# A change to a kernel

A Trainium2 kernel in raw Bass. Each change is traced through the code before it is run; then its result is given, and at the end why.

## The inputs

From the reference program:

~~~python
kernel_name = 'mk_dlrm_tower_d1_rec_r8_03b613'
~~~

The reference program's inputs, by name, type and shape:

~~~text
r_dense_proj: float32 [2048, 128]
ids: int32 [2048, 26]
tbl_0: float32 [12500, 128]
tbl_1: float32 [12500, 128]
tbl_2: float32 [125000, 128]
tbl_3: float32 [1000, 128]
tbl_4: float32 [12500, 128]
tbl_5: float32 [12500, 128]
tbl_6: float32 [12500, 128]
tbl_7: float32 [1250, 128]
tbl_8: float32 [12500, 128]
tbl_9: float32 [1250, 128]
tbl_10: float32 [1250, 128]
tbl_11: float32 [12500, 128]
tbl_12: float32 [1000, 128]
tbl_13: float32 [1000, 128]
tbl_14: float32 [1000, 128]
tbl_15: float32 [1250, 128]
tbl_16: float32 [1000, 128]
tbl_17: float32 [1000, 128]
tbl_18: float32 [1000, 128]
tbl_19: float32 [1000, 128]
tbl_20: float32 [1000, 128]
tbl_21: float32 [1250, 128]
tbl_22: float32 [1250, 128]
tbl_23: float32 [1250, 128]
tbl_24: float32 [12500, 128]
tbl_25: float32 [1250, 128]
W_top1: float32 [607, 512]
b_top1: float32 [512]
W_top2: float32 [512, 256]
b_top2: float32 [256]
W_top3: float32 [256, 1]
~~~

## The kernel

This version passes the check below.

~~~python
import concourse.bass as bass
from concourse import mybir
from contextlib import ExitStack
P = 128
TABLE_ROWS = [12500, 12500, 125000, 1000, 12500, 12500, 12500, 1250, 12500, 1250, 1250, 12500, 1000,
              1000, 1000, 1250, 1000, 1000, 1000, 1000, 1000, 1250, 1250, 1250, 12500, 1250]
BATCH, D, H1, H2 = 2048, 128, 512, 256
FEATURES = len(TABLE_ROWS)
VECS = FEATURES + 1
TILES = BATCH // P
PAIRS = TILES // 2
COLS = 2 * P
SELECTED = [4, 13, 14, 15, 17, 18, 19, 20]
SELECT_ROWS = 1000
CHUNKS = 8
SEL_P = SELECT_ROWS // CHUNKS
NSEL = len(SELECTED)
RAW_SLOTS = 6
BANKS_SEL = NSEL // 2
SEL_STEPS = BANKS_SEL * CHUNKS
GROUPS = [(1, 1, 3), (5, 1, 4), (9, 1, 4), (22, 1, 4), (16, 5, 3)]
NGROUPS = len(GROUPS)
SLOT_OF_GROUP = [sum(n for _, _, n in GROUPS[:g]) for g in range(NGROUPS)]
NGATHER = sum(n for _, _, n in GROUPS)
N_PER = VECS - 1
RECTANGLES = [[(0, 8, 11, 27)],
              [(8, 17, 17, 27), (0, 4, 4, 11), (0, 3, 1, 4)],
              [(17, 22, 22, 27), (8, 12, 12, 17), (4, 8, 8, 11), (4, 7, 5, 8), (8, 11, 9, 12),
               (12, 16, 13, 17), (17, 21, 18, 22), (22, 26, 23, 27)]]
PLACED = []
CHUNK_SIZES = []
for _k, _rectangles in enumerate(RECTANGLES):
    _row = 0
    for _n0, _n1, _m0, _m1 in _rectangles:
        PLACED.append((_k, _row, (_n0, _n1, _m0, _m1)))
        _row += (_n1 - _n0) * (_m1 - _m0)
    CHUNK_SIZES.append(_row)
NPAIRCHUNKS = len(CHUNK_SIZES)
PACKS = 16 * len(PLACED)
HC1, HC2 = H1 // P, H2 // P
GRAM_ROWS = 16
STEPS = ["select0", "group00", "select1", "group01", "select2", "hidden1_0", "group02", "select3", "hidden1_1",
         "group03", "group04", "hidden1_2", "products00", "hidden1_3", "products01", "group10", "hidden2_0",
         "group11", "hidden2_1", "group12", "group13", "group14", "out0", "out1", "products10", "products11"]
NEXT_ONEHOT = "hidden1_3"
MBANKS = 4
USES = []
for _step in STEPS:
    if _step.startswith("select"):
        USES += [f"table{2 * int(_step[-1]) + h}" for h in range(2)]
    elif _step[:5] not in ("group", "produ"):
        USES.append(_step)
MLP_USES = HC1 + HC2 + 2
TILE_USES = HC1 + HC2 + 1
def pair_row(n, m):
    return D + n * N_PER - n * (n - 1) // 2 + (m - n - 1)
def weight_rows():
    for k, row, (n0, n1, m0, m1) in PLACED:
        for n in range(n0, n1):
            m = max(m0, n + 1)
            yield k, row + (n - n0) * (m1 - m0) + (m - m0), pair_row(n, m), m1 - m
def dlrm_tower(nc, dense, ids, tables, w1, b1, w2, b2, w3, ids_scratch, out):
    f32, f32r, f16, i32 = mybir.dt.float32, mybir.dt.float32r, mybir.dt.float16, mybir.dt.int32
    ALU = mybir.AluOpType
    ACT = mybir.ActivationFunctionType
    ctx = ExitStack()
    with ctx:
        def sb(name, shape, dt=f32):
            return ctx.enter_context(nc.sbuf_tensor(name, shape, dt))
        def bank(name):
            return ctx.enter_context(nc.psum_tensor(name, [P, 512], f32))
        def sem(name):
            return ctx.enter_context(nc.semaphore(name))
        ident = sb("ident", [P, P])
        row_number_i = sb("row_number_i", [P, CHUNKS], i32)
        row_number = sb("row_number", [P, CHUNKS])
        ids_all = sb("ids_all", [P, TILES, FEATURES], i32)
        ids_sel = sb("ids_sel", [P, TILES, NSEL])
        ids_sel_t = sb("ids_sel_t", [TILES * NSEL, P], f16)
        ids_spread = sb("ids_spread", [P, 2, NSEL, P], f16)
        gather_ids = sb("gather_ids", [P, 2, FEATURES], i32)
        gathered = sb("gathered", [P, 2, NGATHER, D])
        dense_t = sb("dense_t", [P, BATCH])
        table_hi = sb("table_hi", [P, NSEL, CHUNKS * D], f32r)
        table_lo = sb("table_lo", [P, NSEL, CHUNKS * D], f32r)
        onehot = sb("onehot", [P, CHUNKS, 2, COLS], f32r)
        vecs = sb("vecs", [P, COLS, VECS])
        dense_rows = vecs[:, :, :].rearrange("p b n -> p (b n)")[:, 0:TILES * D].rearrange("p (t d) -> p t d", d=D)
        products_all = sb("products", [P, 2, N_PER, P])
        products = products_all[0:N_PER, :, :, :]
        table_raw = products_all[:, :, :, :].rearrange("p s m b -> p (s m b)")[:, 0:RAW_SLOTS * CHUNKS * D] \
            .rearrange("p (k d) -> p k d", k=RAW_SLOTS)
        packed = sb("packed", [P, NPAIRCHUNKS, COLS])
        w1_dense = sb("w1_dense", [P, H1])
        w1_tail = sb("w1_tail", [P, H1])
        w1_pairs = sb("w1_pairs", [P, NPAIRCHUNKS, H1])
        w2_sb = sb("w2_sb", [P, HC1, H2])
        small_rows = sb("small_rows", [HC1 + 2 * HC2, P])
        small = sb("small", [P, HC1 + 2 * HC2])
        hidden1 = sb("hidden1", [P, HC1, COLS])
        hidden2 = sb("hidden2", [P, HC2, COLS])
        y = sb("y", [P, TILES])
        bank_t = [bank(f"bank_t{k}") for k in range(2)]
        bank_g = [bank(f"bank_g{k}") for k in range(2)]
        bank_m = [bank(f"bank_m{k}") for k in range(MBANKS)]
        s_ident0, s_ident, s_iota, s_consts = sem("s_ident0"), sem("s_ident"), sem("s_iota"), sem("s_consts")
        s_ids, s_dense, s_small = sem("s_ids"), sem("s_dense"), sem("s_small")
        s_raw = [sem(f"s_raw{k}") for k in range(RAW_SLOTS)]
        s_w1d, s_w = sem("s_w1d"), sem("s_w")
        s_ids_f = sem("s_ids_f")
        s_ids_t, s_scratch = sem("s_ids_t"), sem("s_scratch")
        s_zero = sem("s_zero")
        s_setup = sem("s_setup")
        s_setup_act = sem("s_setup_act")
        s_hi, s_lo = sem("s_hi"), sem("s_lo")
        s_w1sum = sem("s_w1sum")
        s_refill = sem("s_refill")
        s_gids = sem("s_gids")
        s_gath = [[sem(f"s_gath{s}_{g}") for g in range(NGROUPS)] for s in range(2)]
        s_spread = sem("s_spread")
        s_onehot = sem("s_onehot")
        s_sel = sem("s_sel")
        s_t = sem("s_t")
        s_t_act, s_t_dve = sem("s_t_act"), sem("s_t_dve")
        s_g = sem("s_g")
        s_g_act, s_g_dve = sem("s_g_act"), sem("s_g_dve")
        s_pack = [sem(f"s_pack{s}") for s in range(2)]
        s_pack_last = [[sem(f"s_pack_last{s}_{k}") for k in range(NPAIRCHUNKS)] for s in range(2)]
        s_mlp = sem("s_mlp")
        s_m_act = sem("s_m_act")
        s_out = sem("s_out")
        block = ctx.enter_context(nc.Block())
        def use_of(i, what):
            if isinstance(i, int) and i == 0:
                return int(what[-1])
            return i * len(USES) + (USES.index(what) - MLP_USES)
        def bank_of(i, what):
            first = isinstance(i, int) and i == 0
            return bank_m[(int(what[-1]) if first else USES.index(what)) % MBANKS]
        LAST_USE = len(USES) * PAIRS - MLP_USES
        def cols_of(s):
            return slice(s * P, (s + 1) * P)
        @block.sync
        def _(sp):
            sp.dma_start(ids_all[:, :, :], ids.rearrange("(p t) f -> p t f", t=TILES)).then_inc(s_ids, 16)
            def load_table(k):
                src = tables[SELECTED[k] - 1].rearrange("(p c) d -> p (c d)", c=CHUNKS)
                if k >= RAW_SLOTS:
                    sp.wait_ge(s_hi, k - RAW_SLOTS + 1)
                    sp.wait_ge(s_lo, k - RAW_SLOTS + 1)
                lead = SEL_P // 16 * 16
                sp.dma_start(table_raw[0:lead, k % RAW_SLOTS, :], src[0:lead, :]).then_inc(s_raw[k % RAW_SLOTS], 16)
                sp.dma_start(table_raw[lead:SEL_P, k % RAW_SLOTS, :], src[lead:SEL_P, :]).then_inc(s_raw[k % RAW_SLOTS], 16)
            def load_spread(i):
                if isinstance(i, int):
                    src = ids_scratch[i * 2 * NSEL:(i + 1) * 2 * NSEL, :]
                else:
                    src = ids_scratch[bass.ds(i * (2 * NSEL), 2 * NSEL), :]
                sp.dma_start(ids_spread[:, :, :, :].rearrange("p s k b -> p (s k b)"),
                             src.rearrange("(a r) b -> a (r b)", a=1).to_broadcast([P, COLS * NSEL])) \
                    .then_inc(s_spread, 16)
            for k in range(2):
                load_table(k)
            sp.wait_ge(s_ids_t, 1)
            sp.dma_start(ids_scratch[:, :], ids_sel_t[:, :]).then_inc(s_scratch, 16)
            sp.wait_ge(s_scratch, 16)
            load_spread(0)
            for k in range(2, NSEL):
                load_table(k)
            sp.dma_start(w1_dense[:, :], w1[0:D, :]).then_inc(s_w1d, 16)
            sp.dma_start(w1_tail[:, :], w1[D + VECS * N_PER // 2:, :]).then_inc(s_w1d, 16)
            sp.dma_start(w2_sb[:, :, :], w2.rearrange("(k p) n -> p k n", p=P)).then_inc(s_w, 16)
            sp.wait_ge(s_zero, 1)
            for k, row, at, count in weight_rows():
                sp.dma_start(w1_pairs[row:row + count, k, :], w1[at:at + count, :]).then_inc(s_w, 16)
            def pack(i, s, first, last):
                t = i * 2 + s
                if not first and s == 0:
                    sp.wait_ge(s_mlp, i * MLP_USES + (HC1 - MLP_USES))
                sp.wait_ge(s_g_act, t * 2 + 2)
                sp.wait_ge(s_g_dve, t * 2 + 2)
                for k, row, (n0, n1, m0, m1) in PLACED:
                    sp.dma_start(packed[row:row + (n1 - n0) * (m1 - m0), k, cols_of(s)],
                                 products[n0:n1, s, m0 - 1:m1 - 1, :]) \
                        .then_inc(s_pack_last[s][k] if last else s_pack[s], 16)
            def iteration(i, first, last):
                if not last:
                    sp.wait_ge(s_onehot, i * SEL_STEPS + SEL_STEPS)
                    load_spread(i + 1)
                for s in range(2):
                    pack(i, s, first, last)
            iteration(0, True, False)
            with sp.Fori(1, PAIRS - 1) as i:
                iteration(i, False, False)
            iteration(PAIRS - 1, False, True)
            sp.wait_ge(s_m_act, LAST_USE + 2 * TILE_USES)
            sp.dma_start(out.rearrange("(p t) o -> p (t o)", t=TILES), y[:, :]).then_inc(s_out, 16)
            sp.wait_ge(s_out, 16)
        @block.gpsimd
        def _(pool):
            pool.memset(ident[:, :], 0.0).then_inc(s_ident0, 1)
            pool.iota(row_number_i[:, :], pattern=[[1, CHUNKS]], base=0, channel_multiplier=CHUNKS).then_inc(s_iota, 1)
            pool.wait_ge(s_ident0, 1)
            pool.affine_select(out=ident[:, :], in_=ident[:, :], compare_op=ALU.not_equal, fill=1.0,
                               base=0, pattern=[[-1, P]], channel_multiplier=1).then_inc(s_ident, 1)
            pool.wait_ge(s_ids, 16)
            pool.tensor_copy(gather_ids[:, 0, :], ids_all[:, 0, :]).then_inc(s_gids, 1)
            def gather_tile(i, s, first, last):
                t = i * 2 + s
                pool.wait_ge(s_gids, t + 1)
                for g, (n0, step, count) in enumerate(GROUPS):
                    if not first:
                        pool.wait_ge(s_t, t * NGROUPS + (g + 1 - 2 * NGROUPS))
                        pool.sem_inc(s_refill, 1)
                    for j in range(count):
                        f = n0 + j * step - 1
                        pool.indirect_dma_start(
                            out=gathered[:, s, SLOT_OF_GROUP[g] + j, :], out_offset=None, in_=tables[f][:, :],
                            in_offset=bass.IndirectOffsetOnAxis(ap=gather_ids[:, s, f:f + 1], axis=0),
                            bounds_check=TABLE_ROWS[f] - 1, oob_is_err=False).then_inc(s_gath[s][g], 16)
                    if g == 1 and not (last and s == 1):
                        if not (first and s == 0):
                            for h in range(NGROUPS):
                                pool.wait_ge(s_gath[1 - s][h], (i + s) * (16 * GROUPS[h][2]))
                        pool.wait_ge(s_ids, 16)
                        nxt = ids_all[:, t + 1, :] if first or last else \
                            ids_all[:, bass.ds(t + 1, 1), :].rearrange("p a f -> p (a f)")
                        pool.tensor_copy(gather_ids[:, 1 - s, :], nxt).then_inc(s_gids, 1)
            def gather_pair(i, first, last):
                for s in range(2):
                    gather_tile(i, s, first, last)
            gather_pair(0, True, False)
            with pool.Fori(1, PAIRS - 1) as i:
                gather_pair(i, False, False)
            gather_pair(PAIRS - 1, False, True)
        @block.tensor
        def _(pe):
            def setup_round(r, parts):
                if r >= 2:
                    pe.wait_ge(s_setup_act, r - 1)
                for dst, src, idn in parts:
                    last = nc.tensor.transpose(dst, src, idn)
                last.then_inc(s_setup, 1)
            pe.wait_ge(s_ident, 1)
            pe.wait_ge(s_ids_f, 1)
            setup_round(0, [(bank_t[0][:, 0:P], ids_sel[:, :, :].rearrange("p t k -> p (t k)"), ident[:, :])])
            pe.wait_ge(s_dense, 16)
            for r in range(1, 5):
                setup_round(r, [(bank_t[r % 2][:, q * P:(q + 1) * P], dense_rows[:, 4 * (r - 1) + q, :], ident[:, :])
                                for q in range(4)])
            pe.wait_ge(s_small, 48)
            ns = HC1 + 2 * HC2
            setup_round(5, [(bank_t[1][:, 0:ns], small_rows[:, :], ident[0:ns, 0:ns])])
            def select(i, q, first):
                for h in range(2):
                    if not first or 2 * q + h >= MBANKS:
                        pe.wait_ge(s_m_act, use_of(i, f"table{2 * q + h}") - (MBANKS - 1))
                if first:
                    pe.wait_ge(s_hi, 2 * q + 2)
                    pe.wait_ge(s_lo, 2 * q + 2)
                for c in range(CHUNKS):
                    pe.wait_ge(s_onehot, i * SEL_STEPS + (q * CHUNKS + c + 1))
                    for h in range(2):
                        for part in (table_hi, table_lo):
                            last = nc.tensor.matmul(bank_of(i, f"table{2 * q + h}")[:, 0:COLS],
                                                    part[0:SEL_P, 2 * q + h, c * D:(c + 1) * D],
                                                    onehot[0:SEL_P, c, h, :],
                                                    start=part is table_hi and c == 0,
                                                    stop=part is table_lo and c == CHUNKS - 1)
                    last.then_inc(s_sel, 1)
            def hidden1_part(c, dst, dense_cols, cols):
                nc.tensor.matmul(dst, w1_dense[:, c * P:(c + 1) * P], dense_cols, start=True, stop=False)
                for k, rows in enumerate(CHUNK_SIZES):
                    last = nc.tensor.matmul(dst, w1_pairs[0:rows, k, c * P:(c + 1) * P], packed[0:rows, k, cols],
                                            start=False, stop=k == NPAIRCHUNKS - 1)
                last.then_inc(s_mlp, 1)
            def hidden2_part(c, dst, cols, stored):
                for k in range(HC1):
                    if c == 0:
                        pe.wait_ge(s_m_act, stored(k))
                    last = nc.tensor.matmul(dst, w2_sb[:, k, c * P:(c + 1) * P], hidden1[:, k, cols],
                                            start=k == 0, stop=k == HC1 - 1)
                last.then_inc(s_mlp, 1)
            def out_part(s, dst):
                for k in range(HC2):
                    col = HC1 + HC2 + k
                    last = nc.tensor.matmul(dst, hidden2[:, k, cols_of(s)], small[:, col:col + 1],
                                            start=k == 0, stop=k == HC2 - 1)
                last.then_inc(s_mlp, 1)
            def tower_step(i, what):
                use = use_of(i, what)
                kind, c = what[:-1], int(what[-1])
                dst = bank_of(i, what)
                if what == "hidden1_0":
                    for s in range(2):
                        pe.wait_ge(s_pack[s], i * PACKS)
                if what == "out0":
                    pe.wait_ge(s_m_act, use_of(i, "hidden2_1") + 1)
                else:
                    pe.wait_ge(s_m_act, use - (MBANKS - 1))
                if kind == "hidden1_":
                    if isinstance(i, int):
                        dense_cols = dense_t[:, (i - 1) * COLS:i * COLS]
                    else:
                        dense_cols = dense_t[:, bass.ds(i * COLS - COLS, COLS)]
                    hidden1_part(c, dst[:, 0:COLS], dense_cols, slice(0, COLS))
                elif kind == "hidden2_":
                    hidden2_part(c, dst[:, 0:COLS], slice(0, COLS), lambda k: use_of(i, f"hidden1_{k}") + 1)
                else:
                    out_part(c, dst[:, 0:1])
            def last_tower(s):
                use = LAST_USE + s * TILE_USES
                t = TILES - 2 + s
                banks = [bank_m[(use + j) % MBANKS] for j in range(TILE_USES)]
                for c in range(HC1):
                    pe.wait_ge(s_m_act, use + c - (MBANKS - 1))
                    nc.tensor.matmul(banks[c][:, 0:P], w1_dense[:, c * P:(c + 1) * P],
                                     dense_t[:, t * P:(t + 1) * P], start=True, stop=False)
                for k, rows in enumerate(CHUNK_SIZES):
                    pe.wait_ge(s_pack_last[s][k], 16 * len(RECTANGLES[k]))
                    for c in range(HC1):
                        last = nc.tensor.matmul(banks[c][:, 0:P], w1_pairs[0:rows, k, c * P:(c + 1) * P],
                                                packed[0:rows, k, cols_of(s)], start=False,
                                                stop=k == NPAIRCHUNKS - 1)
                        if k == NPAIRCHUNKS - 1:
                            last.then_inc(s_mlp, 1)
                for c in range(HC2):
                    hidden2_part(c, banks[HC1 + c][:, 0:P], cols_of(s), lambda k: use + max(k, c) + 1)
                pe.wait_ge(s_m_act, use + HC1 + HC2)
                out_part(s, banks[HC1 + HC2][:, 0:1])
            def transpose_group(i, s, g, first):
                count = GROUPS[g][2]
                u = s * NGROUPS + g
                if first and u < 2:
                    pe.wait_ge(s_setup_act, 5 + u)
                else:
                    pe.wait_ge((s_t_act, s_t_dve)[u % 2], i * NGROUPS + u // 2)
                pe.wait_ge(s_gath[s][g], i * (16 * count) + 16 * count)
                for j in range(count):
                    last = nc.tensor.transpose(bank_t[u % 2][:, j * P:(j + 1) * P],
                                               gathered[:, s, SLOT_OF_GROUP[g] + j, :], ident[:, :])
                last.then_inc(s_t, 1)
            def multiply_half(i, s, h, first):
                if h == 0:
                    pe.wait_ge(s_t_act, i * NGROUPS + (3, 5)[s])
                    pe.wait_ge(s_t_dve, i * NGROUPS + (2, 5)[s])
                    if s == 0:
                        pe.wait_ge(s_m_act, use_of(i, f"table{NSEL - 1}") + 1)
                if not (first and s == 0):
                    pe.wait_ge(s_g_act, i * 4 + (2 * s + h - 1))
                    pe.wait_ge(s_g_dve, i * 4 + (2 * s + h - 1))
                for r in range(GRAM_ROWS):
                    for j in range(4):
                        b = s * P + h * 64 + j * GRAM_ROWS + r
                        last = nc.tensor.matmul(
                            bank_g[h][32 * j:32 * j + N_PER, r * N_PER:(r + 1) * N_PER],
                            vecs[:, b, 0:N_PER], vecs[:, b, 1:VECS], start=True, stop=True)
                last.then_inc(s_g, 1)
            def iteration(i, first, last):
                for step in STEPS:
                    if step.startswith("select"):
                        select(i, int(step[-1]), first)
                    elif step.startswith("group"):
                        transpose_group(i, int(step[-2]), int(step[-1]), first)
                    elif step.startswith("products"):
                        multiply_half(i, int(step[-2]), int(step[-1]), first)
                    elif not first:
                        tower_step(i, step)
            iteration(0, True, False)
            pe.wait_ge(s_w, 16 * (len(list(weight_rows())) + 1))
            pe.wait_ge(s_w1sum, 1)
            with pe.Fori(1, PAIRS - 1) as i:
                iteration(i, False, False)
            iteration(PAIRS - 1, False, True)
            last_tower(0)
            last_tower(1)
        @block.scalar
        def _(act):
            act.dma_start(dense_rows[:, :, :], dense.rearrange("(p t) d -> p t d", t=TILES)).then_inc(s_dense, 16)
            act.dma_start(small_rows[0:HC1, :], b1.rearrange("(c p) -> c p", p=P)).then_inc(s_small, 16)
            act.dma_start(small_rows[HC1:HC1 + HC2, :], b2.rearrange("(c p) -> c p", p=P)).then_inc(s_small, 16)
            act.dma_start(small_rows[HC1 + HC2:HC1 + 2 * HC2, :],
                          w3.rearrange("(c p) o -> c (p o)", p=P)).then_inc(s_small, 16)
            def store(dst, src):
                return nc.scalar.activation(dst, src, ACT.Copy)
            act.wait_ge(s_iota, 1)
            store(hidden1[:, 0, 0:1], row_number_i[:, 0:1])
            act.wait_ge(s_setup, 1)
            store(ids_sel_t[:, :], bank_t[0][:, 0:P]).then_inc(s_ids_t, 1)
            act.wait_ge(s_ids_t, 1)
            act.sem_inc(s_setup_act, 1)
            def split_hi(k):
                act.wait_ge(s_raw[k % RAW_SLOTS], 32 * (k // RAW_SLOTS + 1))
                store(table_hi[0:SEL_P, k, :], table_raw[0:SEL_P, k % RAW_SLOTS, :]).then_inc(s_hi, 1)
            def store_selected(i, q):
                act.wait_ge(s_sel, i * SEL_STEPS + (q + 1) * CHUNKS)
                for k in (2 * q, 2 * q + 1):
                    store(vecs[:, :, SELECTED[k]], bank_of(i, f"table{k}")[:, 0:COLS]).then_inc(s_m_act, 1)
            def relu(dst, src, col):
                nc.scalar.activation(dst, src, ACT.Relu, bias=small[:, col:col + 1]).then_inc(s_m_act, 1)
            def tower_step(i, what):
                c = int(what[-1])
                src = bank_of(i, what)
                at = [w for w in USES if not w.startswith("table")].index(what)
                act.wait_ge(s_mlp, i * MLP_USES + (at + 1 - MLP_USES))
                if what.startswith("hidden1"):
                    relu(hidden1[:, c, :], src[:, 0:COLS], c)
                elif what.startswith("hidden2"):
                    relu(hidden2[:, c, :], src[:, 0:COLS], HC1 + c)
                else:
                    dst = y[:, 2 * i - 2 + c:2 * i - 1 + c] if isinstance(i, int) else y[:, bass.ds(2 * i + (c - 2), 1)]
                    store(dst, src[:, 0:1]).then_inc(s_m_act, 1)
            def last_tower(s):
                use = LAST_USE + s * TILE_USES
                done = (PAIRS - 1) * MLP_USES + s * TILE_USES
                for c in range(HC1):
                    act.wait_ge(s_mlp, done + c + 1)
                    relu(hidden1[:, c, cols_of(s)], bank_m[(use + c) % MBANKS][:, 0:P], c)
                for c in range(HC2):
                    act.wait_ge(s_mlp, done + HC1 + c + 1)
                    relu(hidden2[:, c, cols_of(s)], bank_m[(use + HC1 + c) % MBANKS][:, 0:P], HC1 + c)
                act.wait_ge(s_mlp, done + TILE_USES)
                t = TILES - 2 + s
                store(y[:, t:t + 1], bank_m[(use + HC1 + HC2) % MBANKS][:, 0:1]).then_inc(s_m_act, 1)
            def store_group(i, s, g):
                u = s * NGROUPS + g
                n0, step, count = GROUPS[g]
                act.wait_ge(s_t, i * (2 * NGROUPS) + (u + 1))
                if g == 0:
                    store_dense(i, s)
                store(vecs[:, cols_of(s), n0:n0 + step * (count - 1) + 1:step].rearrange("p b n -> p n b"),
                      bank_t[0][:, 0:count * P].rearrange("p (n b) -> p n b", n=count)).then_inc(s_t_act, 1)
            def store_dense(i, s):
                if isinstance(i, int):
                    src = dense_t[:, (2 * i + s) * P:(2 * i + s + 1) * P]
                else:
                    src = dense_t[:, bass.ds(i * COLS + s * P, P)]
                store(vecs[:, cols_of(s), 0], src)
            def store_products(i, s, h, first):
                if not first and h == 0:
                    act.wait_ge(s_pack[s], i * PACKS)
                act.wait_ge(s_g, i * 4 + (2 * s + h + 1))
                for j in (0, 1):
                    b = h * 64 + j * GRAM_ROWS
                    last = store(products[:, s, :, b:b + GRAM_ROWS],
                                 bank_g[h][32 * j:32 * j + N_PER, 0:GRAM_ROWS * N_PER]
                                 .rearrange("p (r m) -> p m r", r=GRAM_ROWS))
                last.then_inc(s_g_act, 1)
            def iteration(i, first, last):
                for step in STEPS:
                    if step.startswith("select"):
                        q = int(step[-1])
                        if first and q + 2 < BANKS_SEL:
                            split_hi(2 * q + 4)
                            split_hi(2 * q + 5)
                        store_selected(i, q)
                    elif step.startswith("group"):
                        s, g = int(step[-2]), int(step[-1])
                        if (s * NGROUPS + g) % 2 == 0:
                            store_group(i, s, g)
                    elif step.startswith("products"):
                        store_products(i, int(step[-2]), int(step[-1]), first)
                    elif not first:
                        tower_step(i, step)
            split_hi(0)
            split_hi(1)
            for r in range(1, 5):
                act.wait_ge(s_setup, r + 1)
                store(dense_t[:, (r - 1) * 512:r * 512], bank_t[r % 2][:, :]).then_inc(s_setup_act, 1)
            act.wait_ge(s_setup, 6)
            store(small[:, :], bank_t[1][:, 0:HC1 + 2 * HC2]).then_inc(s_setup_act, 1)
            split_hi(2)
            split_hi(3)
            iteration(0, True, False)
            with act.Fori(1, PAIRS - 1) as i:
                iteration(i, False, False)
            iteration(PAIRS - 1, False, True)
            last_tower(0)
            last_tower(1)
        @block.vector
        def _(dve):
            dve.wait_ge(s_ids, 16)
            k = 0
            while k < NSEL:
                run = 1
                while k + run < NSEL and SELECTED[k + run] == SELECTED[k] + run:
                    run += 1
                last = nc.vector.tensor_copy(ids_sel[:, :, k:k + run],
                                             ids_all[:, :, SELECTED[k] - 1:SELECTED[k] - 1 + run])
                k += run
            last.then_inc(s_ids_f, 1)
            nc.vector.memset(w1_pairs[:, :, :], 0.0).then_inc(s_zero, 1)
            dve.wait_ge(s_iota, 1)
            nc.vector.tensor_copy(row_number[:, :], row_number_i[:, :]).then_inc(s_consts, 1)
            dve.wait_ge(s_consts, 1)
            def split_lo(k):
                dve.wait_ge(s_hi, k + 1)
                nc.vector.tensor_tensor(table_lo[0:SEL_P, k, :], table_raw[0:SEL_P, k % RAW_SLOTS, :],
                                        table_hi[0:SEL_P, k, :].bitcast(f32), ALU.subtract).then_inc(s_lo, 1)
            def build_onehot(i, q):
                dve.wait_ge(s_spread, i * 16 + 16)
                for c in range(CHUNKS):
                    if not (isinstance(i, int) and i == 0 and q == 0):
                        dve.wait_ge(s_sel, i * SEL_STEPS + ((q - 1) * CHUNKS + c + 1))
                    nc.vector.tensor_scalar(onehot[0:SEL_P, c, :, :].rearrange("p k (s b) -> p k s b", s=2),
                                            ids_spread[0:SEL_P, :, 2 * q:2 * q + 2, :].rearrange("p s k b -> p k s b"),
                                            row_number[0:SEL_P, c:c + 1], None, ALU.is_equal).then_inc(s_onehot, 1)
            def store_group(i, s, g):
                u = s * NGROUPS + g
                n0, step, count = GROUPS[g]
                dve.wait_ge(s_t, i * (2 * NGROUPS) + (u + 1))
                if g == 0:
                    if isinstance(i, int):
                        src = dense_t[:, (2 * i + s) * P:(2 * i + s + 1) * P]
                    else:
                        src = dense_t[:, bass.ds(i * COLS + s * P, P)]
                    nc.vector.tensor_copy(vecs[:, cols_of(s), 0], src)
                nc.vector.tensor_copy(
                    vecs[:, cols_of(s), n0:n0 + step * (count - 1) + 1:step].rearrange("p b n -> p n b"),
                    bank_t[1][:, 0:count * P].rearrange("p (n b) -> p n b", n=count)).then_inc(s_t_dve, 1)
            def store_products(i, s, h, first):
                if not first and h == 0:
                    dve.wait_ge(s_pack[s], i * PACKS)
                dve.wait_ge(s_g, i * 4 + (2 * s + h + 1))
                for j in (2, 3):
                    b = h * 64 + j * GRAM_ROWS
                    last = nc.vector.tensor_copy(products[:, s, :, b:b + GRAM_ROWS],
                                 bank_g[h][32 * j:32 * j + N_PER, 0:GRAM_ROWS * N_PER]
                                 .rearrange("p (r m) -> p m r", r=GRAM_ROWS))
                last.then_inc(s_g_dve, 1)
            def iteration(i, first, last):
                for step in STEPS:
                    if step.startswith("select"):
                        q = int(step[-1])
                        if q + 1 < BANKS_SEL:
                            if first:
                                split_lo(2 * q + 2)
                                split_lo(2 * q + 3)
                            build_onehot(i, q + 1)
                    elif step.startswith("group"):
                        s, g = int(step[-2]), int(step[-1])
                        if (s * NGROUPS + g) % 2 == 1:
                            store_group(i, s, g)
                    elif step.startswith("products"):
                        store_products(i, int(step[-2]), int(step[-1]), first)
                    elif step == NEXT_ONEHOT and not last:
                        build_onehot(i + 1, 0)
            for k in range(2):
                split_lo(k)
            build_onehot(0, 0)
            dve.wait_ge(s_setup_act, 5)
            iteration(0, True, False)
            dve.wait_ge(s_w1d, 32)
            nc.vector.tensor_tensor(w1_dense[:, :], w1_dense[:, :], w1_tail[:, :], ALU.add).then_inc(s_w1sum, 1)
            with dve.Fori(1, PAIRS - 1) as i:
                iteration(i, False, False)
            iteration(PAIRS - 1, False, True)
_INS = ['r_dense_proj', 'ids'] + [f'tbl_{f}' for f in range(FEATURES)] + ['W_top1', 'b_top1', 'W_top2', 'b_top2', 'W_top3']
def kernel(**inputs):
    import numpy as np
    from concourse import bacc
    from concourse.bass_utils import run_bass_kernel_spmd
    nc = bacc.Bacc("TRN2", target_bir_lowering=False, num_devices=1)
    arrays, aps = {}, {}
    for name in _INS:
        a = np.ascontiguousarray(inputs[name])
        arrays[f"in_{name}"] = a
        aps[name] = nc.dram_tensor(f"in_{name}", a.shape, mybir.dt.from_np(a.dtype), kind="ExternalInput").ap()
    out = nc.dram_tensor("out_y", (BATCH, 1), mybir.dt.float32, kind="ExternalOutput").ap()
    ids_scratch = nc.dram_tensor("ids_scratch", (TILES * NSEL, P), mybir.dt.float16, kind="Internal").ap()
    dlrm_tower(nc, aps['r_dense_proj'], aps['ids'], [aps[f'tbl_{f}'] for f in range(FEATURES)],
               aps['W_top1'], aps['b_top1'], aps['W_top2'], aps['b_top2'], aps['W_top3'], ids_scratch, out)
    r = run_bass_kernel_spmd(nc, [arrays], core_ids=[0])
    return r.results[0]["out_y"]
~~~

## The check

Each version is built for the chip and then run in the instruction-level simulator with its race detector on. The run must end, and the outputs must be finite and agree with the reference within bounds. A version can fail by a data race, a semaphore race, a deadlock, NaN or inf, wrong values, a read of memory that it has not written, or a refusal by the build. The simulator fills memory that was never written with NaN and refuses most reads of bytes that still belong to an earlier tile.

## Change 1, to the kernel above

~~~diff
--- before.py
+++ after.py
@@ -39,10 +39,11 @@
 PACKS = 16 * len(PLACED)
 HC1, HC2 = H1 // P, H2 // P
 GRAM_ROWS = 16
-STEPS = ["select0", "group00", "select1", "group01", "select2", "hidden1_0", "group02", "select3", "hidden1_1",
-         "group03", "group04", "hidden1_2", "products00", "hidden1_3", "products01", "group10", "hidden2_0",
-         "group11", "hidden2_1", "group12", "group13", "group14", "out0", "out1", "products10", "products11"]
-NEXT_ONEHOT = "hidden1_3"
+STEPS = ["select0", "group00", "select1", "group01", "select2", "group02", "hidden1_0", "select3", "group03",
+         "group04", "hidden1_1", "products00", "hidden1_2", "products01", "group10", "group11", "group12",
+         "group13", "group14", "hidden1_3", "products10", "hidden2_0", "products11", "hidden2_1", "out0", "out1"]
+NEXT_ONEHOT = "group12"
+SPREAD_AT = 25
 MBANKS = 4
 USES = []
 for _step in STEPS:
@@ -159,19 +160,21 @@
                 sp.dma_start(ids_spread[:, :, :, :].rearrange("p s k b -> p (s k b)"),
                              src.rearrange("(a r) b -> a (r b)", a=1).to_broadcast([P, COLS * NSEL])) \
                     .then_inc(s_spread, 16)
-            for k in range(2):
-                load_table(k)
+            load_table(0)
             sp.wait_ge(s_ids_t, 1)
             sp.dma_start(ids_scratch[:, :], ids_sel_t[:, :]).then_inc(s_scratch, 16)
             sp.wait_ge(s_scratch, 16)
             load_spread(0)
-            for k in range(2, NSEL):
+            for k in range(4, NSEL):
                 load_table(k)
             sp.dma_start(w1_dense[:, :], w1[0:D, :]).then_inc(s_w1d, 16)
             sp.dma_start(w1_tail[:, :], w1[D + VECS * N_PER // 2:, :]).then_inc(s_w1d, 16)
             sp.dma_start(w2_sb[:, :, :], w2.rearrange("(k p) n -> p k n", p=P)).then_inc(s_w, 16)
             sp.wait_ge(s_zero, 1)
-            for k, row, at, count in weight_rows():
+            for n, (k, row, at, count) in enumerate(weight_rows()):
+                if n == SPREAD_AT:
+                    sp.wait_ge(s_onehot, SEL_STEPS)
+                    load_spread(1)
                 sp.dma_start(w1_pairs[row:row + count, k, :], w1[at:at + count, :]).then_inc(s_w, 16)
             def pack(i, s, first, last):
                 t = i * 2 + s
@@ -184,7 +187,7 @@
                                  products[n0:n1, s, m0 - 1:m1 - 1, :]) \
                         .then_inc(s_pack_last[s][k] if last else s_pack[s], 16)
             def iteration(i, first, last):
-                if not last:
+                if not first and not last:
                     sp.wait_ge(s_onehot, i * SEL_STEPS + SEL_STEPS)
                     load_spread(i + 1)
                 for s in range(2):
@@ -376,7 +379,13 @@
             last_tower(1)
         @block.scalar
         def _(act):
-            act.dma_start(dense_rows[:, :, :], dense.rearrange("(p t) d -> p t d", t=TILES)).then_inc(s_dense, 16)
+            lead = SEL_P // 16 * 16
+            for k in range(1, 4):
+                src = tables[SELECTED[k] - 1].rearrange("(p c) d -> p (c d)", c=CHUNKS)
+                act.dma_start(table_raw[0:lead, k, :], src[0:lead, :]).then_inc(s_raw[k], 16)
+                act.dma_start(table_raw[lead:SEL_P, k, :], src[lead:SEL_P, :]).then_inc(s_raw[k], 16)
+                if k == 1:
+                    act.dma_start(dense_rows[:, :, :], dense.rearrange("(p t) d -> p t d", t=TILES)).then_inc(s_dense, 16)
             act.dma_start(small_rows[0:HC1, :], b1.rearrange("(c p) -> c p", p=P)).then_inc(s_small, 16)
             act.dma_start(small_rows[HC1:HC1 + HC2, :], b2.rearrange("(c p) -> c p", p=P)).then_inc(s_small, 16)
             act.dma_start(small_rows[HC1 + HC2:HC1 + 2 * HC2, :],
~~~

### Trace

1. The diff, hunk by hunk.
- Constants: `STEPS` is reordered, `NEXT_ONEHOT` goes from `"hidden1_3"` to `"group12"`, and `SPREAD_AT = 25` is new. This touches the per-engine order of all work, `USES`, and the point where the next pair's first `onehot` quarter is built.
- sync, setup: only table 0 is loaded before the ids; `range(4, NSEL)` follows. Touches `table_raw`, `s_raw`.
- sync, weights: at row 25 there is a wait on `s_onehot` and `load_spread(1)`. Touches `ids_spread`, `s_spread`.
- sync, `iteration`: the first trip no longer loads the spread.
- scalar: tables 1 to 3 are loaded from here, with the dense DMA after table 1. Touches `table_raw`, `s_raw[1..3]`, `s_dense`.

The tensor and vector blocks have no edits of their own, but both read `STEPS`, and vector reads `NEXT_ONEHOT`.

2. Does the new `STEPS` alter the bank rotation? `USES` skips groups and products. The new order gives table0 to table5, hidden1_0, table6, table7, hidden1_1, hidden1_2, hidden1_3, hidden2_0, hidden2_1, out0, out1: 16 entries. The old list gives the same sequence. `MLP_USES` = 8 still matches the last eight plus hidden1_0 offset, since `use_of` is unchanged by value. The banks and `s_m_act` counts stand.

3. Group order is 00, 01, 02, 03, 04, 10 to 14 as before, so `s_t`, `s_t_act` and `s_t_dve` counts hold. products00 needs 3 scalar and 2 vector group stores; group04 precedes it. products10 needs 5 and 5; group14 precedes it.

4. Are the table loads complete and ordered? SP loads 0, then 4, 5, 6, 7; ACT loads 1, 2, 3. All eight appear. Each slot gets 16 + 16 = 32, and `split_hi` waits for `32 * (k // RAW_SLOTS + 1)`. Slot 1 is reused by k = 7, behind `sp.wait_ge(s_hi, 2)` and `s_lo` 2. `s_hi` reaches 2 only after ACT passed `s_raw[1]` ≥ 32, so the two rounds' increments are ordered. `lead` is 112, and both pieces fit `SEL_P` = 125. On ACT `k`, `src` and `lead` are locals defined before use, and a DMA from ACT is an ordinary HWDGE issue. No fault here.

5. Can SP stall at row 25? `weight_rows` yields 8 + 16 + 31 = 55 rows, so index 25 exists and `load_spread(1)` is issued once. It waits for `s_onehot` ≥ `SEL_STEPS` = BANKS_SEL * CHUNKS = 32. For pair 0 vector increments 8 in `build_onehot(0, 0)` and 8 each at select0, select1, select2: 32 in all. The last quarter needs `s_sel` from select2, which needs tables 4 and 5, and split_lo(6), split_lo(7), all of whose loads SP already issued. None of that needs the remaining weight rows. The wait is met, and all reads of `ids_spread` for pair 0 have completed by then, so the overwrite is ordered. `s_spread` reaches 32.

6. Who builds the first quarter of pair 1? The vector `iteration` dispatches with one chain:
`if step.startswith("select"):` ... `elif step.startswith("group"):` ... `elif step.startswith("products"):` ... `elif step == NEXT_ONEHOT and not last: build_onehot(i + 1, 0)`.
With `NEXT_ONEHOT = "hidden1_3"` that step matched none of the first three tests and reached the fourth. Now the step is `"group12"`, which begins with `"group"`. The second branch takes it: s = 1, g = 2, u = 7, odd, so `store_group(i, 1, 2)` runs and the chain ends. No other step equals `"group12"`.

So `build_onehot(i + 1, 0)` is never issued for any i. The only q = 0 build left is the call `build_onehot(0, 0)` before the first iteration.

7. Does another call make up for it? At select0, select1 and select2 vector calls `build_onehot(i, q + 1)`, which gives q = 1, 2, 3 only. The diff leaves the vector block alone. After pair 0, `s_onehot` rests at 32.

8. The tensor queue at pair 1, select0: `pe.wait_ge(s_onehot, i * SEL_STEPS + (q * CHUNKS + c + 1))` with i = 1, q = 0, c = 0 asks for 33. Before it, the `s_m_act` waits of select0 concern earlier uses, and `s_w` and `s_w1sum` are fed by SP and by vector after pair 0.

The vector queue at pair 1, select0: `build_onehot(1, 1)`. `s_spread` ≥ 32 is met from step 5. Then `dve.wait_ge(s_sel, i * SEL_STEPS + ((q - 1) * CHUNKS + c + 1))` with i = 1, q = 1, c = 0 asks for `s_sel` ≥ 33.

`s_sel` stands at 32 after pair 0 (4 selects of 8). Its 33rd increment is on the last matmul of c = 0 of select0 of pair 1, behind the 33rd `s_onehot`. The 33rd `s_onehot` is the `tensor_scalar` behind the 33rd `s_sel`. Each engine waits on the other, and neither has another instruction that could advance the count.

9. Can the rest of the kernel release them? `s_onehot` is incremented only in `build_onehot` and `s_sel` only in `select`. ACT stops at `store_selected(1, 0)` waiting for `s_sel` ≥ 40. SP, in its loop, waits for `s_onehot` ≥ 64. The cycle stays closed.

10. Does pair 0 fail sooner? In pair 0 PE, ACT and DVE skip the tower, and groups and products keep their mutual order. `vecs` is overwritten by `store_selected` of pair 1 only after ACT passed the `s_g` wait of products11. Store of products needs no pack in the first trip. `dense_rows`, which shares bytes with `vecs`, is read by the setup transposes before the first store to `vecs`, since ACT waits for all setup rounds first. No earlier fault shows.

11. The later reorder, briefly: `pack(i, 0)` waits `s_mlp` ≥ 8i − 4, the four hidden1 parts of the preceding pair. In the new order hidden1_3 precedes products10, and nothing before it waits on pack of the same pair. That opens no second cycle.

12. Weighing: every schedule finishes pair 0 and then reaches step 8's cycle in pair 1's select0. No operand is illegal, and no unordered access was found ahead of it. The forecast is a hang, with PE waiting for `s_onehot` 33 and DVE for `s_sel` 33.

Verdict before the run: it deadlocks (chance of passing: 2 in 100).

### Result

The version deadlocked.

~~~text
DeadlockException: Deadlock detected!
simulate(): machine quiescent with 16 timeline(s) still parked — deadlock:
  Core 0: PE waits for DVE, DVE waits for PE.
  The program has branches, so an instruction said to be still to come may never run.
  Core 0: PE is stuck at I-1268 (Matmult, kernel.py:268): s_onehot (Sem137) is 32 and must be >= 33. DVE I-2958 (TensorScalarPtr, kernel.py:514) would add 1, but DVE is stuck at it; 47 more instructions would add to it.
  Core 0: DVE is stuck at I-2958 (TensorScalarPtr, kernel.py:514): s_sel (Sem138) is 32 and must be >= 33. PE I-1271 (Matmult, kernel.py:268) would add 1, but comes 3 instructions after I-1268, where PE is stuck;
~~~

## Trying a fix

Step 6 found this fault: `"group12"` is caught before the `NEXT_ONEHOT` branch. PE parks at `s_onehot` 32 of 33, DVE at `s_sel` 32 of 33. Making that test independent supplies the missing quarter at the chosen point; restoring `"hidden1_3"` would undo it. No other branch tests `NEXT_ONEHOT`.

~~~diff
--- before.py
+++ after.py
@@ -553,5 +553,5 @@
                     elif step.startswith("products"):
                         store_products(i, int(step[-2]), int(step[-1]), first)
-                    elif step == NEXT_ONEHOT and not last:
+                    if step == NEXT_ONEHOT and not last:
                         build_onehot(i + 1, 0)
             for k in range(2):
~~~

At `group12` vector now stores u = 7, then adds eight to `s_onehot`, so pair 1 begins at 40. The build needs select3's `s_sel` counts and the next spread; SP's load waits only for the current pair's four quarters, so no cycle closes. `group14` on vector follows the build, which only delays it. The remaining risk is a fault in the reordered loop trips, which the deadlock hid; their pack, bank and store counts recount correctly. Chance of passing: 88 in 100.

The patched version passed the check.

The run confirms the cure: the group store and the first-quarter build both run at `group12`, and the reordered later pairs pass (not run on a chip). It gives up no part of the change. One correction to the forecast: the load does not wait "only" for the current pair's quarters; from pair 1 on, SP first passes the preceding pair's `pack`, with `sp.wait_ge(s_g_act, t * 2 + 2)`.

## Why change 1 failed

An arm of an `elif` chain is reached only by names that no earlier arm accepts; the rule comes from the code. The earlier value `"hidden1_3"` matched no earlier arm, which is what protected the old kernel. The Trainium skill's page on debugging hangs lists unsatisfiable semaphore waits as a cause of hangs, so a chip would hang too (not run).

The trace in hindsight. The forecast was right, and by the real cause. Step 6 decided it, by following the `elif` chain, and step 8 gave both values that the message reports.

A false step: step 2, "`MLP_USES` = 8 still matches the last eight plus hidden1_0 offset". The last eight entries of `USES` are table7 and seven tower uses; hidden1_0 stands before table6. The 8 counts the tower entries, 4 + 2 + 2. Its conclusion that the rotation is unchanged holds. Step 1's "only table 0 is loaded before the ids" is right only for the `ids_scratch` store: SP's first DMA loads `ids_all`, ahead of table 0.

Recounted and right: 55 weight rows, 32 increments in pair 0, ACT's wait of 40, SP's of 64. The patched version, with the same `STEPS`, table loads and `SPREAD_AT`, settles the doubts of steps 4, 5 and 11 for the simulator.

To carry over. When a named step that triggers extra work is moved to a step of another kind, follow the dispatch chain with the new name and check that the arm holding the work is still reached; then recount the semaphore increments that this work supplies.
